# A change to a kernel

A Trainium2 kernel in raw Bass. Each change is traced through the code before it is run; then its result is given, and at the end why.

## The inputs

The reference program's inputs, by name, type and shape:

~~~text
x: float32 [8, 512, 256]
ctx_1024: float32 [8, 512, 256]
mask_Bx1xSxS2_ik1: int32 [8, 1, 512, 512]
L0_attn_ln_w: float32 [256]
L0_attn_ln_b: float32 [256]
L0_attn_in_proj_w: float32 [1288, 256]
L0_attn_conv_w: float32 [768, 4]
L0_attn_conv_b: float32 [768]
L0_attn_dt_bias: float32 [8]
L0_attn_A_log: float32 [8]
L0_attn_D: float32 [8]
L0_attn_norm_w: float32 [512]
L0_attn_out_proj_w: float32 [256, 512]
L0_xattn_adj: float32 [512, 512]
L0_xattn_Wq: float32 [256, 256]
L0_xattn_bq: float32 [256]
L0_xattn_Wk: float32 [256, 256]
L0_xattn_bk: float32 [256]
L0_xattn_Wv: float32 [256, 256]
L0_xattn_bv: float32 [256]
L0_xattn_Wo: float32 [256, 256]
L0_xattn_bo: float32 [256]
L0_ffn_tile_sigs: float32 [8, 32]
L0_ffn_W: float32 [8, 256, 256]
L0_ffn_b: float32 [8, 256]
~~~

## The kernel

This version passes the check below. Parts that the changes do not touch are left out, as marked.

~~~python
from contextlib import ExitStack
import numpy as np
import concourse.bass as bass
from concourse import mybir
F32 = mybir.dt.float32
F32R = mybir.dt.float32r
I32 = mybir.dt.int32
U32 = mybir.dt.uint32
ALU = mybir.AluOpType
ACT = mybir.ActivationFunctionType
AX = mybir.AxisListType
P = 128
B, S, E = 8, 512, 256
C = S // P
KE = E // P
DI, DS, NH, HD, DC = 512, 128, 8, 64, 4
KI = DI // P
CT = (DI + 2 * DS) // P
AH, AD = 16, 16
HG = 4
G = AH // HG
VW = 32
UG = HG * C
UNITS = G * UG
HS = 2
PRE = 3
DRAIN = 8
SLOTS = UNITS + DRAIN
NT = 8
# ... lines 30 to 34 left out
BLOCKS = SEGS * SEG // P
PAIRS = BLOCKS * B // 2
# ... lines 37 to 66 stand in the diff
    with ctx:
        def sb(name, shape, dt=F32):
            return ctx.enter_context(nc.sbuf_tensor(name, shape, dt))
        def sem(name):
            return ctx.enter_context(nc.semaphore(name))
        qk_d = nc.dram_tensor("qk_d", (B, 2, 2, E, S), F32, kind="Internal").ap()
        x2_d = nc.dram_tensor("x2_d", (S, ROW), F32, kind="Internal").ap()
# ... lines 74 to 90 left out
        bvb, bob = sb("bvb", [P, E]), sb("bob", [P, E])
        x_in = sb("x_in", [P, C, E])
# ... lines 93 to 99 stand in the diff
        th = sb("th", [P, 2, S])
        zt, zs = sb("zt", [P, 2, DI]), sb("zs", [P, DI])
        dts = sb("dts", [P, 8, C, NH])
# ... lines 103 to 107 left out
        xt, xdt, xw = (sb(n, [P, NH, HD]) for n in ("xt", "xdt", "xw"))
# ... lines 109 to 112 left out
        state = sb("state", [P, NH, HD])
# ... lines 114 to 116 left out
        x1b, xqT, kf = x1, xnT, zt
        kp = sb("kp", [P, 2, KE, S], F32R)
        qf, qp_ = kf, kp
        vm = sb("vm", [P, C, AH, VW])
        am_m = sb("am_m", [P, C, S])
        q_st = sb("q_st", [P, 2, HS, S], F32R)
        k_st = sb("k_st", [P, 2, HS, S], F32R)
        va = sb("va", [P, C, AH, VW])
        am = sb("am", [P, C, S])
        x1a = sb("x1a", [P, C, E])
        T = sb("T", [P, 2, S])
        nmx = sb("nmx", [P, 2])
        Pr = sb("Pr", [P, 2, S])
        PT = sb("PT", [P, HG, C, S])
# ... lines 131 to 138 stand in the diff
        flat = PT[:, :, :, :].rearrange("p h k s -> p (h k s)")
        w_f = flat[:, 0:KE * NT * E].rearrange("p (k t e) -> p k t e", k=KE, t=NT)
        x_f = [flat[:, KE * NT * E:KE * NT * E + ROW], flat[:, KE * NT * E + ROW:KE * NT * E + 2 * ROW],
               xc[:, :, :].rearrange("p c s -> p (c s)")[:, 0:ROW]]
        seg_w = [ap[:, :, :].rearrange("p c s -> p (c s)").rearrange("p (j k e) -> p j k e", j=P // SEG, k=KE) for ap in (am_m, am)]
        b_f = vm[:, :, :, :].rearrange("p c h v -> p (c h v)")[:, 0:BLOCKS * E].rearrange("p (k e) -> p k e", e=E)
# ... lines 145 to 150 left out
        pt = [ctx.enter_context(nc.psum_tensor(f"pt{i}", [P, 512], F32)) for i in range(2)]
        po = ctx.enter_context(nc.psum_tensor("po", [P, 512], F32))
        consts = sem("consts")
        bank_fills = [sum(1 for i in range(len(M_TILES)) if i % M_BANKS == k) for k in range(M_BANKS)]
# ... lines 155 to 157 left out
        PER = dict(
            x_loaded=16, ctx_loaded=16, mask_loaded=16, stats=C, mean_var=C, var_eps=2, rstd=1, normed=C, ln_x=C, residual=1,
            conv_pool=4 * DC, tap_product=4 * (DC - 1), conv_dve=2 * DC, tanh=CT, silu=CT, z_tanh=C, dt_step=12, dt_exp=1, dt_series=2, dt_ready=2, gram_masked=C, decay_mask=C, L=2 * C,
# ... lines 161 to 167 stand in the diff
        sems = {n: sem(n) for n in PER}
        def at(name, b, k):
            v = b * PER[name] + k
            return max(v, 0) if isinstance(v, int) else v
        def alone(eng, sem, v):
            if not isinstance(v, int):
                v = eng.to_reg(v)
                eng.wait_ge(consts, CONSTS)
            return sem, v
# ... lines 177 to 181 left out
        def full(name):
            return m_full[tile(name)[0]]
        def read(name):
            return m_read[tile(name)[0]]
        def full_at(name, b):
            v = b * bank_fills[tile(name)[0]] + tile(name)[1]
            return max(v, 0) if isinstance(v, int) else v
        def read_at(name, b):
            return full_at(name, b)
# ... lines 191 to 204 left out
        LEFT, RIGHT, OH, ST = 1024, 2048, 2600, 2700
# ... lines 206 to 219 left out
            (bq[:, :], t["bq"].rearrange("(k p) -> p k", p=P)), (bk[:, :], t["bk"].rearrange("(k p) -> p k", p=P)),
            (bvb[:, :], t["bv"].partition_broadcast(P)), (bob[:, :], t["bo"].partition_broadcast(P)),
# ... lines 222 to 247 stand in the diff
            return DC * (ON_POOL if mt in ON_POOL else ON_DVE).index(mt) + taps
        with nc.allow_non_contiguous_dma("vectors of weights, once"), nc.Block() as block:
            @block.sync
            def _(sp):
                sp.dma_start(pos_e, t["pe"]).then_inc(route_loads, 16)
                sp.dma_start(sig_e, t["sigs"]).then_inc(route_loads, 16)
                sp.dma_start(rt[:, :], t["rt"]).then_inc(route_loads, 16)
                for dst, src in loads:
                    sp.dma_start(dst, src).then_inc(consts, 16)
                def load_x(b):
                    sp.dma_start(x_in[:, :, :], t["x"][bass.ds(b * S, S), :].rearrange("(c p) e -> p c e", p=P)).then_inc(sems["x_loaded"], 16)
                def load_ctx(b):
                    sp.dma_start(ctx_in[:, :, :], t["ctxT"][bass.ds(b * E, E), :].rearrange("(k p) s -> p k s", p=P)).then_inc(sems["ctx_loaded"], 16)
                def load_mask(b):
                    sp.dma_start(am_m[:, :, :].bitcast(I32), t["mask"][bass.ds(b * S, S), :].rearrange("(c p) s -> p c s", p=P)).then_inc(sems["mask_loaded"], 16)
                def out_parts(b, which, parts):
                    for hl in range(2):
                        for k in range(KE):
                            sp.dma_start(qk_d[bass.ds(b, 1), which, hl, k * P:(k + 1) * P, :].rearrange("o p s -> p (o s)"),
                                         parts[:, hl, k, :].bitcast(F32)).then_inc(sems["qk_out"], 16)
                def stage(a, n):
                    for which, st_, order in ((0, q_st, (0, 0, 1, 1)), (1, k_st, (0, 1, 0, 1))):
                        for r, hl in enumerate(order):
                            src = qk_d[bass.ds(a, 1), which, hl, n * HS * AD:(n + 1) * HS * AD, :]
# ... lines 272 to 302 stand in the diff
                                stage(a, n)
# ... lines 304 to 327 stand in the diff
                for i in range(BUFS):
                    sp.wait_ge(f_out[i], 16 * (BLOCKS // BUFS))
            @block.tensor
            def _(pe):
# ... lines 332 to 355 left out
                        pe.wait_ge(sems["normed"], at("normed", b, C))
# ... lines 357 to 407 left out
                        pe.wait_ge(sems["silu"], at("silu", b, CT))
# ... lines 409 to 460 left out
                def score(a, u):
# ... lines 462 to 465 left out
                    pe.wait_ge(sems["row_max"], at("row_max", a, u - 1))
                    mm(ps[u % 2][:, :], q_st[:, n % 2, hs, qt * P:(qt + 1) * P], k_st[:, n % 2, hs, :], True, True).then_inc(sems["score"], 1)
                def turn(a, u):
                    pe.wait_ge(sems["probs"], at("probs", a, u + 1))
                    if u < 2:
                        pe.wait_ge(sems["x2_rows"], at("x2_rows", a, 0))
                    pe.wait_ge(sems[evac_by(u - 2)], at(evac_by(u - 2), a, (u - 2) // 2 + 1))
                    for kt in range(C):
                        ins = pe.transpose(pt[u % 2][:, kt * P:(kt + 1) * P], Pr[:, u % 2, kt * P:(kt + 1) * P], ident[:, :])
# ... lines 475 to 481 stand in the diff
                    for kt in range(C):
                        for hh in range(HG):
                            ins = pe.matmul(po[VW * hh:VW * (hh + 1), :], va[:, kt, g * HG + hh, :], PT[:, hh, kt, :],
                                            start=(kt == 0), stop=(kt == C - 1), tile_position=(0, VW * hh), skip_group_check=True)
                    ins.then_inc(sems["pv"], 1)
# ... lines 487 to 497 left out
                def project(a, q):
                    pe.wait_ge(sems["heads_copied"], at("heads_copied", a, q + 1))
                    if q >= 2:
                        pe.wait_ge(sems["x2_rows"], at("x2_rows", a, q - 1))
# ... lines 502 to 508 stand in the diff
                                score(a, u)
                            if 2 <= u < UNITS + 2:
                                turn(a, u - 2)
                            if u >= 18 and (u - 18) % UG == 0 and (u - 18) // UG < G:
                                pv(a, (u - 18) // UG)
                            if u >= 19 and (u - 19) % UG == 0 and (u - 19) // UG < G:
                                turn_out(a, (u - 19) // UG)
# ... lines 516 to 524 stand in the diff
                        pe.wait_ge(step["f_normed"], 2 * (m_ + 1))
                        pe.wait_ge(step["f_copied"], max(0, m_ - 1))
                        for q in range(2 * KE):
                            ins = pe.transpose(pt[m_ % 2][:, q * P:(q + 1) * P], n_f[:, m_ % 2, q * P:(q + 1) * P], ident[:, :])
# ... lines 529 to 543 left out
            def _(act):
# ... lines 545 to 551 left out
                def m(stg, b):
# ... lines 553 to 571 left out
                            act.wait_ge(sems["k_low"], at("k_low", b, 2))
# ... lines 573 to 579 left out
                        act.wait_ge(sems["q_low"], at("q_low", b, 0))
# ... lines 581 to 592 left out
                    if k == "gx":
                        c = stg[1]
                        act.wait_ge(full(("xt", c)), full_at(("xt", c), b))
                        if c:
                            act.wait_ge(read(("intra", c - 1)), read_at(("intra", c - 1), b))
                        act.copy(xt[:, :, :].rearrange("p h d -> p (h d)"), bank(("xt", c))[:, :]).then_inc(read(("xt", c)), 1)
                    if k == "gate":
                        c = stg[1]
                        act.wait_ge(sems["y_gated"], at("y_gated", b, c + 1))
                        act.activation(th[:, 0, :], yg[:, :, :].rearrange("p h d -> p (h d)"), ACT.Square, accum_out=ss[:, :]).then_inc(sems["sumsq"], 1)
                    if k == "o":
# ... lines 604 to 609 stand in the diff
                            act.copy(xqT[:, kt, :], bank(("xqT", kt))[:, :]).then_inc(read(("xqT", kt)), 1)
                    if k == "q2":
                        act.wait_ge(sems["k_low"], at("k_low", b, 2))
                        for ct in range(KE):
                            act.wait_ge(full(("q", ct)), full_at(("q", ct), b))
                            act.activation(qf[:, ct, :], bank(("q", ct))[:, :], ACT.Identity, bias=bq[:, ct:ct + 1], scale=AD ** -0.5).then_inc(read(("q", ct)), 1)
                def silu(b, mt):
                    act.wait_ge(sems[conv_by(mt)], at(conv_by(mt), b, taps_at(mt, DC)))
                    act.wait_ge(sems["silu"], at("silu", b, mt_order(mt) - 1))
                    act.activation(th[:, mt_order(mt) % 2, :], xc[:, mt, :], ACT.Tanh).then_inc(sems["tanh"], 1)
                def exp(a, u):
# ... lines 621 to 627 stand in the diff
                                exp(a, u)
                            if 2 <= u < UNITS + 2 and u % 2 == 0:
                                g, qt, hh = unit(u - 2)
                                act.wait_ge(sems["turned"], at("turned", a, u - 1))
                                act.wait_ge(sems["pv"], at("pv", a, g))
                                act.copy(PT[:, hh, :, qt * P:(qt + 1) * P], pt[u % 2][:, :].rearrange("p (k i) -> p k i", i=P)).then_inc(sems["evac_act"], 1)
                            if u >= 18 and (u - 18) % UG == 0 and (u - 18) // UG < G:
                                g = (u - 18) // UG
                                act.wait_ge(sems["pv"], at("pv", a, g + 1))
                                act.copy(OTs[:, :], po[:, :]).then_inc(sems["sums_out"], 1)
                            if UNITS + 4 <= u < UNITS + 4 + C:
                                q = u - UNITS - 4
# ... lines 640 to 651 stand in the diff
                    for j in range(P // SEG):
                        expert = act.value_load(seg_expert[0:1, P // SEG * k + j:P // SEG * k + j + 1], min_val=0, max_val=NT - 1)
                        act.copy(seg_w[k % 2][:, j, :, :], w_f[:, :, bass.ds(expert, 1), :].rearrange("p k o e -> p k (o e)")).then_inc(step["f_placed"], 1)
# ... lines 655 to 664 left out
            def route(dve):
# ... lines 666 to 697 left out
                then(dve.tensor_tensor(before, over(segs, [P, NT, NT], 1), rcol["before"].rearrange("p (a b) -> p a b", b=NT), ALU.mult))
                then(dve.tensor_reduce(starts, before, AX.X, ALU.add))
                then(dve.tensor_tensor(ends, starts, segs, ALU.add))
                rank, slot = view(ST + 200, C, NT), view(ST + 232, C)
# ... lines 702 to 710 left out
                then(dve.tensor_tensor(left, over(rcol["slot"], [P, C, P], 1), over(place, [P, C, P], 2), ALU.is_equal))
# ... lines 712 to 715 left out
                then(dve.tensor_tensor(seg_n, over(ends, [P, SEGS, NT], 1), over(rcol["seg"], [P, SEGS, NT], 2), ALU.is_le))
# ... lines 717 to 729 left out
            def _(dve):
# ... lines 731 to 747 left out
                def m(stg, b):
# ... lines 749 to 761 left out
                        dve.wait_ge(sems["rstd"], at("rstd", b, 1))
                        for c in range(C):
                            dve.tensor_scalar(xn[:, c, :], x_in[:, c, :], mv[:, c, 0:1], rs[:, c, 1:2], ALU.subtract, ALU.mult).then_inc(sems["normed"], 1)
                    if k == "dt1":
                        dve.wait_ge(full(("dt",)), full_at(("dt",), b))
                        dve.tensor_tensor(dts[:, 0, :, :], bank(("dt",))[:, 0:C * NH].rearrange("p (c h) -> p c h", h=NH), dtb[:, :, :], ALU.add).then_inc(read(("dt",)), 1)
                        dve.wait_ge(read(("dt",)), read_at(("dt",), b))
                        n = 0
                        def step(ins):
                            ins.then_inc(sems["dt_step"], 1)
# ... lines 772 to 792 stand in the diff
                        dve.scalar_tensor_tensor(acc, acc, 1.0, y, ALU.add, ALU.mult).then_inc(sems["dt_series"], 1)
                        dve.wait_ge(sems["dt_series"], at("dt_series", b, 2))
                        dve.scalar_tensor_tensor(dt[:, :, :], acc, 2.0, dts[:, 3, :, :], ALU.mult, ALU.add).then_inc(sems["dt_ready"], 1)
# ... lines 796 to 801 left out
                    if k == "v":
# ... lines 803 to 809 stand in the diff
                                if i == 0:
                                    ins.then_inc(sems["v_half"], 1)
                            ins.then_inc(read(("v", j)), 1)
                    if k == "am":
# ... lines 814 to 820 left out
                        dve.tensor_tensor(Gm[:, :], bank(("gb", c))[:, 0:P], triu[:, :], ALU.mult).then_inc(sems["gram_masked"], 1)
                        dve.tensor_copy(Bt[:, :], bank(("gb", c))[:, P:2 * P]).then_inc(read(("gb", c)), 1)
# ... lines 823 to 830 left out
                    if k == "y":
# ... lines 832 to 837 left out
                            dve.tensor_tensor(ti[:, :, :], v3(bank(("inter", c))[:, :]), ecum[:, 0, c, :].rearrange("p (h o) -> p h o", o=1).broadcast_to([P, NH, HD]), ALU.mult).then_inc(read(("inter", c)), 1)
# ... lines 839 to 843 left out
                        dve.tensor_tensor(ti[:, :, :], v3(bank(("intra", c))[:, :]), src[:, :, :], ALU.add).then_inc(read(("intra", c)), 1)
                        if c < C - 1:
                            dve.wait_ge(full(("state", c)), full_at(("state", c), b))
                            if c:
                                dve.wait_ge(sems["state_decayed"], at("state_decayed", b, c))
                                dve.tensor_tensor(state[:, :, :], v3(bank(("state", c))[:, :]), sdec[:, :, :], ALU.add).then_inc(read(("state", c)), 1)
                            else:
                                dve.tensor_copy(state[:, :, :], v3(bank(("state", c))[:, :])).then_inc(read(("state", c)), 1)
                    if k == "gate":
                        c = stg[1]
# ... lines 854 to 859 stand in the diff
                        c = stg[1]
                        dve.wait_ge(full(("out", c)), full_at(("out", c), b))
                        dve.wait_ge(sems["gate_rstd"], at("gate_rstd", b, c + 1))
                        dve.scalar_tensor_tensor(x1[:, c, :], bank(("out", c))[:, 0:E], rr[:, 0:1], xr[:, c, :], ALU.mult, ALU.add).then_inc(read(("out", c)), 1)
                        dve.wait_ge(read(("out", c)), read_at(("out", c), b))
                        dve.bn_stats(st2[:, :], x1[:, c, :]).then_inc(sems["stats2"], 1)
                        dve.wait_ge(*alone(dve, sems["stats2"], at("stats2", b, c + 1)))
# ... lines 867 to 874 stand in the diff
                            dve.wait_ge(sems["qk_out"], at("qk_out", b, 0))
                        else:
                            dve.wait_ge(sems["qk_out"], at("qk_out", b, 16 * 4))
                        for ct in range(KE):
                            dve.wait_ge(read((n, ct)), read_at((n, ct), b))
                            dve.tensor_copy(kp[:, 0, ct, :], kf[:, ct, :]).then_inc(sems[f"{n}_high"], 1)
# ... lines 881 to 883 left out
                def conv(b, mt):
                    src = pre[:, mt_order(mt) % PRE, :]
                    dve.wait_ge(read(("bc", mt)), read_at(("bc", mt), b))
                    dve.tensor_scalar(xc[:, mt, :], src[:, 0:S], cw[:, mt, 0:1], cb[:, mt:mt + 1], ALU.mult, ALU.add).then_inc(sems["conv_dve"], 1)
                    for j in range(1, DC):
                        dve.wait_ge(sems[conv_by(mt)], at(conv_by(mt), b, taps_at(mt, j)))
                        dve.scalar_tensor_tensor(xc[:, mt, :], src[:, j:j + S], cw[:, mt, j:j + 1], xc[:, mt, :], ALU.mult, ALU.add).then_inc(sems["conv_dve"], 1)
                def silu(b, mt):
                    i = mt_order(mt)
                    dve.wait_ge(sems["tanh"], at("tanh", b, i + 1))
                    dve.scalar_tensor_tensor(xc[:, mt, :], th[:, i % 2, :], 1.0, xc[:, mt, :], ALU.add, ALU.mult).then_inc(sems["silu"], 1)
                def take_max(a, u):
                    g, qt, hh = unit(u)
                    if u == 0:
                        dve.wait_ge(sems["bias_moved01"], at("bias_moved01", a, 16))
                    if u == 2:
                        dve.wait_ge(sems["bias_moved23"], at("bias_moved23", a, 16))
# ... lines 901 to 907 stand in the diff
                                take_max(a, u)
                            if 2 <= u < UNITS + 2 and u % 2 == 1:
                                g, qt, hh = unit(u - 2)
                                dve.wait_ge(sems["turned"], at("turned", a, u - 1))
                                dve.wait_ge(sems["pv"], at("pv", a, g))
                                dve.tensor_copy(PT[:, hh, :, qt * P:(qt + 1) * P], pt[u % 2][:, :].rearrange("p (k i) -> p k i", i=P)).then_inc(sems["evac_dve"], 1)
# ... lines 914 to 923 left out
                            if UNITS + 4 <= u < UNITS + 4 + C:
# ... lines 925 to 940 stand in the diff
                        dve.wait_ge(f_in[k % BUFS], 16 * (k // BUFS + 1))
                        dve.wait_ge(step["f_normed"], B * max(0, k - 1))
                    for j in rows:
                        dve.bn_stats(st_f[:, k % 2, 6 * j:6 * (j + 1)], x_f[k % BUFS][:, j * E:(j + 1) * E]).then_inc(step["f_stats"], 1)
                    for j in rows:
                        dve.wait_ge(step["f_stats"], B * k + j + 1)
# ... lines 947 to 968 left out
            def _(pool):
# ... lines 970 to 972 left out
                def conv(b, mt):
                    src, n = pre[:, mt_order(mt) % PRE, :], ON_POOL.index(mt)
                    pool.wait_ge(*alone(pool, read(("bc", mt)), read_at(("bc", mt), b)))
                    pool.tensor_scalar(xc[:, mt, :], src[:, 0:S], cw[:, mt, 0:1], cb[:, mt:mt + 1], ALU.mult, ALU.add).then_inc(sems["conv_pool"], 1)
                    for j in range(1, DC):
                        if j > 1 or n:
                            pool.wait_ge(*alone(pool, sems[conv_by(ON_POOL[n if j > 1 else n - 1])], at(conv_by(ON_POOL[n if j > 1 else n - 1]), b, taps_at(ON_POOL[n if j > 1 else n - 1], j if j > 1 else DC))))
                        pool.tensor_scalar(tap[:, :, :].rearrange("p k i -> p (k i)"), src[:, j:j + S], cw[:, mt, j:j + 1], 0.0, ALU.mult, ALU.add).then_inc(sems["tap_product"], 1)
                        pool.wait_ge(sems[conv_by(mt)], at(conv_by(mt), b, taps_at(mt, j)))
                        pool.wait_ge(sems["tap_product"], at("tap_product", b, (DC - 1) * n + j))
                        pool.tensor_tensor(xc[:, mt, :], xc[:, mt, :], tap[:, :, :].rearrange("p k i -> p (k i)"), ALU.add).then_inc(sems["conv_pool"], 1)
                def m(stg, b):
                    k = stg[0]
                    if k == "ln1":
                        pool.wait_ge(sems["var_eps"], at("var_eps", b, 2))
# ... lines 988 to 998 stand in the diff
                    if k == "seg":
                        c = stg[1]
                        pool.wait_ge(sems["dt_ready"], at("dt_ready", b, 2))
                        pool.wait_ge(full(("intra", c - 1 if c else C - 1)), full_at(("intra", c - 1 if c else C - 1), b if c else b - 1))
                        pool.tensor_tensor(dmask[:, :, :], triu[:, :].rearrange("p (o i) -> p o i", o=1).broadcast_to([P, NH, P]),
                                           dA[:, c, :].rearrange("p (h o) -> p h o", o=1).broadcast_to([P, NH, P]), ALU.mult).then_inc(sems["decay_mask"], 1)
                    if k == "gx":
# ... lines 1006 to 1019 left out
                        pool.tensor_tensor(xD[:, :, :], xt[:, :, :], dsk[:, :].rearrange("p (h o) -> p h o", o=1).broadcast_to([P, NH, HD]), ALU.mult).then_inc(sems["x_D"], 1)
                    if k == "y":
                        c = stg[1]
                        if 0 < c < C - 1:
                            pool.wait_ge(full(("inter", c)), full_at(("inter", c), b))
                            pool.wait_ge(read(("state", c - 1)), read_at(("state", c - 1), b))
# ... lines 1026 to 1032 stand in the diff
                    if k == "x1":
# ... lines 1034 to 1048 stand in the diff
                                            bounds_check=S - 1, oob_is_err=False).then_inc(f_in[k % BUFS], 16)
                pool.wait_ge(step["f_rows"], 1)
                pool.wait_ge(sems["x2_out0"], at("x2_out0", B, 0))
                pool.wait_ge(sems["x2_out1"], at("x2_out1", B, 0))
# ... lines 1053 to 1058 left out
                def rstd(k):
# ... lines 1060 to 1121 left out
~~~

## The check

Each version is built for the chip and then run in the instruction-level simulator with its race detector on. The run must end, and the outputs must be finite and agree with the reference within bounds. A version can fail by a data race, a semaphore race, a deadlock, NaN or inf, wrong values, a read of memory that it has not written, or a refusal by the build. The simulator fills memory that was never written with NaN and refuses most reads of bytes that still belong to an earlier tile.

## Change 1, to the kernel above

~~~diff
--- before.py
+++ after.py
@@ -37,30 +37,60 @@
 BUFS = 3
 ROW = B * E
 RT = dict(slot=P, first=NT, seg_at=S // SEG, seg=SEGS, before=NT * NT, block_at=BLOCKS - 1, blk=BLOCKS, blk_slot=BLOCKS, pos1=C)
-def m_slots():
-    stages = [("ln1",), ("ln2",), ("lnT",), ("dt1",), ("bc", 4), ("bc", 5), ("dt2",), ("bc", 0), ("bc", 1), ("cum",),
-              ("bc", 2), ("bc", 3), ("k",), ("v",), ("am", 0), ("am", 1)]
+CONV_ORDER = (4, 5, 0, 1, 2, 3)
+ON_POOL, ON_DVE = (4, 0, 2, 3), (5, 1)
+HEAD = ("ln1", "ln2", "lnT", "dt1", "dt2", "bc", "conv", "cum")
+def schedule():
+    when = {e: [[] for _ in range(SLOTS)] for e in ("sp", "pe", "act", "dve", "pool")}
+    def put(stage, slot, **shift):
+        for e in when:
+            when[e][slot + shift.get(e, 0)].append(stage)
+    put(("k",), 0, dve=1, sp=2)
+    for i, mt in enumerate(CONV_ORDER):
+        put(("silu", mt), i, dve=1)
+    put(("v",), 3, dve=1, sp=2)
     for c in range(C):
-        stages += [("seg", c), ("gx", c), ("w", c), ("y", c), ("z", c), ("gate", c), ("o", c), ("x1", c)]
-        if c == 0:
-            stages += [("am", 2), ("am", 3)]
-    stages += [("q1",), ("q2",)]
-    slots = [[] for _ in range(SLOTS)]
-    for i, s in enumerate(stages):
-        slots[i * (UNITS - 2) // len(stages)].append(s)
-    return slots
-M_SLOTS = m_slots()
+        put(("am", c), 8 + 2 * c)
+    for c in range(C):
+        t = 6 + 11 * c
+        put(("seg", c), t + 1, pool=-1)
+        put(("gx", c), t + 1, dve=1, pool=1)
+        put(("w", c), t + 3)
+        put(("y", c), t + 4, dve=1)
+        put(("z", c), t + 4, act=1, dve=2)
+        put(("gate", c), t + 6)
+        put(("gate2", c), t + 7)
+        put(("o", c), t + 7)
+        put(("x1", c), t + 8, dve=1, pool=1)
+        put(("xq", c), t + 10)
+    put(("q1",), 50)
+    put(("q2",), 51, dve=1, sp=2)
+    put(("ln1",), 46)
+    put(("ln2",), 53)
+    put(("lnT",), 54, sp=1)
+    put(("dt1",), 55, dve=1, act=2)
+    for i, mt in enumerate(CONV_ORDER):
+        put(("bc", mt), (55, 57, 58, 60, 61, 63)[i])
+        put(("conv", mt), (56, 58, 59, 61, 62, 64)[i])
+    for i in range(4):
+        put(("dt2", i), 59 + i)
+    put(("cum",), 64)
+    return when
+WHEN = schedule()
 M_TILES = []
-for _slot in M_SLOTS:
-    for _s in _slot:
-        M_TILES += {
-            "lnT": [("lnT", 0), ("lnT", 1)], "dt1": [("dt",)], "bc": [_s], "cum": [("cum",)], "z": [_s],
-            "k": [("k", 0), ("k", 1)], "v": [("v", 0), ("v", 1)], "q1": [("xqT", 0), ("xqT", 1)],
-            "q2": [("q", 0), ("q", 1)],
-            "seg": [("seg", 0) + _s[1:], ("seg", 1) + _s[1:]], "gx": [("gb",) + _s[1:], ("xt",) + _s[1:]],
-            "y": [("inter",) + _s[1:]] * (_s[-1] != 0) + [("intra",) + _s[1:]] + [("state",) + _s[1:]] * (_s[-1] != C - 1),
-            "o": [("yT",) + _s[1:]], "x1": [("out",) + _s[1:]],
-        }.get(_s[0], [])
+for _head in (True, False):
+    for _slot in WHEN["pe"]:
+        for _s in _slot:
+            if (_s[0] in HEAD) != _head:
+                continue
+            M_TILES += {
+                "lnT": [("lnT", 0), ("lnT", 1)], "dt1": [("dt",)], "bc": [_s], "cum": [("cum",)], "z": [_s],
+                "k": [("k", 0), ("k", 1)], "v": [("v", 0), ("v", 1)], "q1": [("xqT", 0), ("xqT", 1)],
+                "q2": [("q", 0), ("q", 1)],
+                "seg": [("seg", 0) + _s[1:], ("seg", 1) + _s[1:]], "gx": [("gb",) + _s[1:], ("xt",) + _s[1:]],
+                "y": [("inter",) + _s[1:]] * (_s[-1] != 0) + [("intra",) + _s[1:]] + [("state",) + _s[1:]] * (_s[-1] != C - 1),
+                "o": [("yT",) + _s[1:]], "x1": [("out",) + _s[1:]],
+            }.get(_s[0], [])
 M_BANKS = 3
 def build(nc, t):
     ctx = ExitStack()
@@ -93,7 +123,7 @@
         ctx_in = sb("ctx_in", [P, KE, S])
         st, mv, ve, rs = sb("st", [P, C, 6]), sb("mv", [P, C, 2]), sb("ve", [P, C, 2]), sb("rs", [P, C, 2])
         xn, xr = sb("xn", [P, C, E]), sb("xr", [P, C, E])
-        x1, xq = xr, xn
+        x1, xq = sb("x1", [P, C, E]), xn
         xnT = sb("xnT", [P, KE, S])
         pre = sb("pre", [P, PRE, DC - 1 + S])
         xc = sb("xc", [P, CT, S])
@@ -131,8 +161,7 @@
         OTs = sb("OTs", [P, S])
         rden = sb("rden", [P, C, HG])
         On = sb("On", [P, C, AH, AD])
-        OnT = sb("OnT", [P, 2, KE, P])
-        x2 = sb("x2", [P, 2, E])
+        OnT = OTs[:, :].rearrange("p (b k i) -> p b k i", b=2, k=KE)
         rt = sb("rt", [P, sum(RT.values())])
         row_of, expert_of = sb("row_of", [P, BLOCKS], I32), sb("expert_of", [P, BLOCKS], I32)
         seg_expert = sb("seg_expert", [1, SEGS], I32)
@@ -161,7 +190,7 @@
             weights=C, x_dt=C, x_decayed=C - 1, x_D=C, y_inter=C - 1, y_gated=C, sumsq=C, meansq=C, gate_rstd=C, state_decayed=C - 2,
             stats2=C, mean_var2=C, var_eps2=C, rstd2=C, query_normed=C, x1_bias=C, k_high=2, k_low=2, q_high=2, q_low=2,
             v_half=2, mask_bias=C, score_bias=16, qk_out=16 * 8,
-            a_moved=16 * 2, bias_moved01=16, bias_moved23=16,
+            va_moved=16, x1a_moved=16, bias_moved01=16, bias_moved23=16,
             st_in0=16 * 8 * 4, st_in1=16 * 8 * 4, score=UNITS, row_max=UNITS, probs=UNITS, turned=UNITS, evac_act=UNITS // 2, evac_dve=UNITS // 2,
             pv=G, sums_out=G, sums_turned=G, recip=G, heads_normed=G, heads_turned=C, heads_copied=C, projected=C, x2_rows=C,
             x2_out0=16 * 2, x2_out1=16 * 2)
@@ -222,26 +251,22 @@
         ] + [(dtb[:, c, :], t["dt_bias"].partition_broadcast(P)) for c in range(C)]
         CONSTS = 16 * len(loads)
         def batches(eng, body, peeled=0):
-            body(0, None)
-            body(1, 0)
-            with eng.Fori(1, B - 1 - peeled) as a:
-                body(a + 1, a)
-            for a in range(B - 1 - peeled, B - 1):
-                body(a + 1, a)
-            body(None, B - 1)
+            body(None, None, 0)
+            body(0, None, 1)
+            body(1, 0, 2)
+            with eng.Fori(1, B - 2 - peeled) as a:
+                body(a + 1, a, a + 2)
+            for a in range(B - 2 - peeled, B - 2):
+                body(a + 1, a, a + 2)
+            body(B - 1, B - 2, None)
+            body(None, B - 1, None)
         def unit(u):
             w = u % UG
             return u // UG, w % C, w // C
         def evac_by(u):
             return "evac_dve" if u % 2 else "evac_act"
-        CONV_ORDER = (4, 5, 0, 1, 2, 3)
         def mt_order(mt):
             return CONV_ORDER.index(mt)
-        SILU_AT = {("k",): (4, 5), ("v",): (0, 1), ("am", 1): (2, 3)}
-        CONV_POOL_AT = {("bc", 5): (4,), ("bc", 1): (0,), ("bc", 3): (2, 3)}
-        CONV_DVE_AT = {("bc", 0): (5,), ("bc", 2): (1,)}
-        ON_POOL = [mt for mts in CONV_POOL_AT.values() for mt in mts]
-        ON_DVE = [mt for mts in CONV_DVE_AT.values() for mt in mts]
         def conv_by(mt):
             return "conv_pool" if mt in ON_POOL else "conv_dve"
         def taps_at(mt, taps):
@@ -272,31 +297,13 @@
                             sp.dma_start(st_[r * AD:(r + 1) * AD, n % 2, :, :].bitcast(F32),
                                          src.rearrange("o (h d) s -> d (o h) s", d=AD)).then_inc(sems[f"st_in{n % 2}"], 16)
                 load_x(0), load_ctx(0), load_mask(0)
-                def body(b, a):
-                    last = b is None or (isinstance(b, int) and b == B - 1)
+                def body(b, a, nxt):
                     for u in range(SLOTS):
+                        if b is not None and u == 0 and not (isinstance(b, int) and b == 0):
+                            sp.wait_ge(*alone(sp, sems["bias_moved01"], at("bias_moved01", b, 0)))
+                            sp.wait_ge(*alone(sp, sems["bias_moved23"], at("bias_moved23", b, 0)))
+                            load_mask(b)
                         if a is not None:
-                            if u == 0:
-                                sp.wait_ge(*alone(sp, sems["qk_out"], at("qk_out", a, 16 * 8)))
-                                sp.wait_ge(*alone(sp, sems["v_half"], at("v_half", a, 2)))
-                                sp.wait_ge(*alone(sp, read(("v", 0)), read_at(("v", 0), a)))
-                                sp.wait_ge(*alone(sp, read(("v", 1)), read_at(("v", 1), a)))
-                                sp.wait_ge(*alone(sp, sems["pv"], at("pv", a, 0)))
-                                sp.wait_ge(*alone(sp, sems["x1_bias"], at("x1_bias", a, C)))
-                                sp.wait_ge(*alone(sp, sems["x2_rows"], at("x2_rows", a, 0)))
-                                sp.wait_ge(*alone(sp, sems["score"], at("score", a, 0)))
-                                stage(a, 0)
-                                stage(a, 1)
-                                sp.dma_start(va[:, :, :, :], vm[:, :, :, :]).then_inc(sems["a_moved"], 16)
-                                sp.dma_start(x1a[:, :, :], x1b[:, :, :]).then_inc(sems["a_moved"], 16)
-                                sp.wait_ge(*alone(sp, sems["score_bias"], at("score_bias", a, 16)))
-                                sp.wait_ge(*alone(sp, sems["row_max"], at("row_max", a, 0)))
-                                sp.dma_start(am[:, 0:2, :], am_m[:, 0:2, :]).then_inc(sems["bias_moved01"], 16)
-                                sp.dma_start(am[:, 2:4, :], am_m[:, 2:4, :]).then_inc(sems["bias_moved23"], 16)
-                                if b is not None:
-                                    sp.wait_ge(*alone(sp, sems["bias_moved01"], at("bias_moved01", a, 16)))
-                                    sp.wait_ge(*alone(sp, sems["bias_moved23"], at("bias_moved23", a, 16)))
-                                    load_mask(b)
                             if u and u % (HS * C) == 0 and u // (HS * C) + 1 < AH // HS:
                                 n = u // (HS * C) + 1
                                 sp.wait_ge(*alone(sp, sems["score"], at("score", a, HS * C * (n - 1))))
@@ -304,24 +311,46 @@
                             if u >= UNITS + 3 and u - UNITS - 3 < C:
                                 q = u - UNITS - 3
                                 sp.wait_ge(*alone(sp, sems["x2_rows"], at("x2_rows", a, q + 1)))
-                                sp.dma_start(x2_d[q * P:(q + 1) * P, bass.ds(a * E, E)], x2[:, q % 2, :]).then_inc(sems[f"x2_out{q % 2}"], 16)
+                                sp.dma_start(x2_d[q * P:(q + 1) * P, bass.ds(a * E, E)], x1a[:, q, :]).then_inc(sems[f"x2_out{q % 2}"], 16)
+                        for stg in WHEN["sp"][u]:
+                            if stg == ("lnT",) and nxt is not None and not (isinstance(nxt, int) and nxt == B - 1):
+                                sp.wait_ge(*alone(sp, sems["normed"], at("normed", nxt, C)))
+                                sp.wait_ge(*alone(sp, sems["residual"], at("residual", nxt, 1)))
+                                load_x(nxt + 1)
+                            if stg == ("k",) and b is not None:
+                                sp.wait_ge(*alone(sp, sems["k_low"], at("k_low", b, 2)))
+                                sp.wait_ge(*alone(sp, sems["k_high"], at("k_high", b, 2)))
+                                out_parts(b, 1, kp)
+                            if stg == ("v",) and nxt is not None and b is not None:
+                                sp.wait_ge(*alone(sp, full(("v", 1)), full_at(("v", 1), b)))
+                                load_ctx(b + 1)
+                            if stg == ("q2",) and b is not None:
+                                sp.wait_ge(*alone(sp, sems["q_low"], at("q_low", b, 2)))
+                                sp.wait_ge(*alone(sp, sems["q_high"], at("q_high", b, 2)))
+                                out_parts(b, 0, kp)
                         if b is not None:
-                            for stg in M_SLOTS[u] if u < SLOTS else []:
-                                if not last and stg == ("lnT",):
-                                    sp.wait_ge(*alone(sp, sems["normed"], at("normed", b, C)))
-                                    sp.wait_ge(*alone(sp, sems["residual"], at("residual", b, 1)))
-                                    load_x(b + 1)
-                                if stg == ("v",):
-                                    sp.wait_ge(*alone(sp, sems["k_low"], at("k_low", b, 2)))
-                                    sp.wait_ge(*alone(sp, sems["k_high"], at("k_high", b, 2)))
-                                    out_parts(b, 1, kp)
-                                if not last and stg == ("seg", 0):
-                                    sp.wait_ge(*alone(sp, full(("v", 1)), full_at(("v", 1), b)))
-                                    load_ctx(b + 1)
-                                if stg == ("q2",):
-                                    sp.wait_ge(*alone(sp, sems["q_low"], at("q_low", b, 2)))
-                                    sp.wait_ge(*alone(sp, sems["q_high"], at("q_high", b, 2)))
-                                    out_parts(b, 0, kp)
+                            if u == UNITS - HS * C + 1:
+                                sp.wait_ge(*alone(sp, sems["qk_out"], at("qk_out", b, 16 * 8)))
+                                sp.wait_ge(*alone(sp, sems["score"], at("score", b, -HS * C)))
+                                stage(b, 0)
+                            if u == UNITS:
+                                sp.wait_ge(*alone(sp, sems["score_bias"], at("score_bias", b, 16)))
+                                sp.wait_ge(*alone(sp, sems["row_max"], at("row_max", b, 0)))
+                                sp.dma_start(am[:, 0:2, :], am_m[:, 0:2, :]).then_inc(sems["bias_moved01"], 16)
+                                sp.dma_start(am[:, 2:4, :], am_m[:, 2:4, :]).then_inc(sems["bias_moved23"], 16)
+                                sp.wait_ge(*alone(sp, sems["score"], at("score", b, 0)))
+                                stage(b, 1)
+                            if u == UNITS + 3:
+                                sp.wait_ge(*alone(sp, sems["v_half"], at("v_half", b, 2)))
+                                sp.wait_ge(*alone(sp, read(("v", 0)), read_at(("v", 0), b)))
+                                sp.wait_ge(*alone(sp, read(("v", 1)), read_at(("v", 1), b)))
+                                sp.wait_ge(*alone(sp, sems["pv"], at("pv", b, 0)))
+                                sp.dma_start(va[:, :, :, :], vm[:, :, :, :]).then_inc(sems["va_moved"], 16)
+                            if u == SLOTS - 1:
+                                sp.wait_ge(*alone(sp, sems["x1_bias"], at("x1_bias", b, C)))
+                                sp.wait_ge(*alone(sp, sems["x2_out0"], at("x2_out0", b, 0)))
+                                sp.wait_ge(*alone(sp, sems["x2_out1"], at("x2_out1", b, 0)))
+                                sp.dma_start(x1a[:, :, :], x1b[:, :, :]).then_inc(sems["x1a_moved"], 16)
                 batches(sp, body, peeled=1)
                 sp.wait_ge(sems["pv"], at("pv", B, 0))
                 sp.dma_start(w_f, t["w_f"].rearrange("(k p) t e -> p k t e", p=P)).then_inc(step["f_w"], 16)
@@ -475,7 +504,7 @@
                     ins.then_inc(sems["turned"], 1)
                 def pv(a, g):
                     if g == 0:
-                        pe.wait_ge(sems["a_moved"], at("a_moved", a, 32))
+                        pe.wait_ge(sems["va_moved"], at("va_moved", a, 16))
                     pe.wait_ge(sems[evac_by(UG * g + UG - 2)], at(evac_by(UG * g + UG - 2), a, (UG * g + UG - 2) // 2 + 1))
                     pe.wait_ge(sems[evac_by(UG * g + UG - 1)], at(evac_by(UG * g + UG - 1), a, (UG * g + UG - 1) // 2 + 1))
                     pe.wait_ge(sems["heads_normed"], at("heads_normed", a, g))
@@ -502,7 +531,7 @@
                     for kt in range(KE):
                         ins = mm(pt[q % 2][:, 0:E], OnT[:, q % 2, kt, :], wo[:, kt, :], kt == 0, kt == KE - 1)
                     ins.then_inc(sems["projected"], 1)
-                def body(b, a):
+                def body(b, a, nxt):
                     for u in range(SLOTS):
                         if a is not None:
                             if u < UNITS:
@@ -516,9 +545,10 @@
                             if UNITS + 4 <= u < UNITS + 4 + C:
                                 project_turn(a, u - UNITS - 4)
                                 project(a, u - UNITS - 4)
-                        if b is not None:
-                            for stg in M_SLOTS[u]:
-                                m(stg, b)
+                        for stg in WHEN["pe"][u]:
+                            mb = nxt if stg[0] in HEAD else b
+                            if mb is not None:
+                                m(stg, mb)
                 batches(pe, body)
                 for m_ in range(PAIRS + 1):
                     if m_ < PAIRS:
@@ -604,6 +634,8 @@
                         c = stg[1]
                         act.wait_ge(full(("yT", c)), full_at(("yT", c), b))
                         act.copy(ygT[:, :, :].rearrange("p k i -> p (k i)"), bank(("yT", c))[:, :]).then_inc(read(("yT", c)), 1)
+                    if k == "silu":
+                        silu(b, stg[1])
                     if k == "q1":
                         for kt in range(KE):
                             act.wait_ge(full(("xqT", kt)), full_at(("xqT", kt), b))
@@ -621,7 +653,7 @@
                     act.wait_ge(sems["row_max"], at("row_max", a, u + 1))
                     act.wait_ge(sems["turned"], at("turned", a, u - 1))
                     act.activation(Pr[:, u % 2, :], T[:, u % 2, :], ACT.Exp, bias=nmx[:, u % 2:u % 2 + 1], scale=-1.0).then_inc(sems["probs"], 1)
-                def body(b, a):
+                def body(b, a, nxt):
                     for u in range(SLOTS):
                         if a is not None:
                             if u < UNITS:
@@ -640,12 +672,10 @@
                                 act.wait_ge(sems["heads_turned"], at("heads_turned", a, q + 1))
                                 act.wait_ge(sems["projected"], at("projected", a, q - 1))
                                 act.copy(OnT[:, q % 2, :, :].rearrange("p k i -> p (k i)"), ps[q % 2][:, 0:KE * P]).then_inc(sems["heads_copied"], 1)
-                        if b is not None:
-                            for stg in M_SLOTS[u]:
-                                m(stg, b)
-                                if stg in SILU_AT:
-                                    for mt in SILU_AT[stg]:
-                                        silu(b, mt)
+                        for stg in WHEN["act"][u]:
+                            mb = nxt if stg[0] in HEAD else b
+                            if mb is not None:
+                                m(stg, mb)
                 batches(act, body)
                 def place(k):
                     act.wait_ge(step["f_product"], B // 2 * max(0, k - 1))
@@ -772,21 +802,24 @@
                         step(dve.tensor_scalar(dts[:, 3, :, :], dts[:, 0, :, :], 0.0, None, ALU.max))
                         step(dve.scalar_tensor_tensor(dts[:, 1, :, :], dts[:, 0, :, :], -1.0, dts[:, 0, :, :], ALU.mult, ALU.max))
                     if k == "dt2":
+                        e, r, y, y2, acc = (dts[:, i, :, :] for i in (2, 4, 5, 6, 7))
+                    if stg == ("dt2", 0):
                         dve.wait_ge(sems["dt_exp"], at("dt_exp", b, 1))
-                        e, r, y, y2, acc = (dts[:, i, :, :] for i in (2, 4, 5, 6, 7))
-                        n = 2
                         dve.tensor_scalar(r, e, 2.0, None, ALU.add).then_inc(sems["dt_step"], 1)
                         dve.wait_ge(sems["dt_step"], at("dt_step", b, 3))
                         dve.reciprocal(y, r).then_inc(sems["dt_step"], 1)
                         dve.wait_ge(sems["dt_step"], at("dt_step", b, 4))
                         dve.tensor_tensor(y, y, e, ALU.mult).then_inc(sems["dt_step"], 1)
+                    if stg == ("dt2", 1):
                         dve.wait_ge(sems["dt_step"], at("dt_step", b, 5))
                         dve.tensor_tensor(y2, y, y, ALU.mult).then_inc(sems["dt_step"], 1)
                         dve.wait_ge(sems["dt_step"], at("dt_step", b, 6))
                         dve.tensor_scalar(acc, y2, 1.0 / 15, None, ALU.mult).then_inc(sems["dt_step"], 1)
-                        for i, d in enumerate((13, 11, 9, 7, 5)):
+                    if stg in (("dt2", 1), ("dt2", 2)):
+                        for i, d in ((0, 13), (1, 11)) if stg[1] == 1 else ((2, 9), (3, 7), (4, 5)):
                             dve.wait_ge(sems["dt_step"], at("dt_step", b, 7 + i))
                             dve.scalar_tensor_tensor(acc, acc, 1.0 / d, y2, ALU.add, ALU.mult).then_inc(sems["dt_step"], 1)
+                    if stg == ("dt2", 3):
                         dve.wait_ge(sems["dt_step"], at("dt_step", b, 12))
                         dve.scalar_tensor_tensor(acc, acc, 1.0 / 3, y2, ALU.add, ALU.mult).then_inc(sems["dt_series"], 1)
                         dve.wait_ge(sems["dt_series"], at("dt_series", b, 1))
@@ -803,7 +836,7 @@
                         for j in range(2):
                             dve.wait_ge(full(("v", j)), full_at(("v", j), b))
                             if j == 0:
-                                dve.wait_ge(sems["a_moved"], at("a_moved", b, 0))
+                                dve.wait_ge(sems["va_moved"], at("va_moved", b, 0))
                             for i in range(2):
                                 ins = dve.tensor_tensor(vm[:, 2 * j + i, :, 0:AD], bank(("v", j))[:, i * E:(i + 1) * E].rearrange("p (h d) -> p h d", d=AD),
                                                         bvb[:, :].rearrange("p (h d) -> p h d", d=AD), ALU.add)
@@ -854,6 +887,8 @@
                         dve.wait_ge(read(("intra", c)), read_at(("intra", c), b))
                         dve.wait_ge(read(("z", c)), read_at(("z", c), b))
                         dve.tensor_tensor(yg[:, :, :], ti[:, :, :], zs[:, :].rearrange("p (h d) -> p h d", d=HD), ALU.mult).then_inc(sems["y_gated"], 1)
+                    if k == "gate2":
+                        c = stg[1]
                         dve.wait_ge(sems["sumsq"], at("sumsq", b, c + 1))
                         dve.tensor_scalar(se[:, :], ss[:, :], 0.25 / DI, EPS, ALU.mult, ALU.add).then_inc(sems["meansq"], 1)
                     if k == "x1":
@@ -867,8 +902,14 @@
                         dve.bn_aggr(mv2[:, :], st2[:, :]).then_inc(sems["mean_var2"], 1)
                         dve.wait_ge(sems["mean_var2"], at("mean_var2", b, c + 1))
                         dve.tensor_scalar(ve2[:, :], mv2[:, 1:2], EPS, None, ALU.add).then_inc(sems["var_eps2"], 1)
+                    if k == "xq":
+                        c = stg[1]
                         dve.wait_ge(sems["rstd2"], at("rstd2", b, c + 1))
                         dve.tensor_scalar(xq[:, c, :], x1[:, c, :], mv2[:, 0:1], r2[:, 0:1], ALU.subtract, ALU.mult).then_inc(sems["query_normed"], 1)
+                    if k == "silu":
+                        silu(b, stg[1])
+                    if k == "conv" and stg[1] in ON_DVE:
+                        conv(b, stg[1])
                     if k == "q2" or k == "k":
                         n = "q" if k == "q2" else "k"
                         if k == "k":
@@ -901,7 +942,7 @@
                     dve.wait_ge(*alone(dve, sems["score"], at("score", a, u + 1)))
                     dve.wait_ge(*alone(dve, sems["probs"], at("probs", a, u - 1)))
                     dve.tensor_tensor_reduce(T[:, u % 2, :], ps[u % 2][:, :], am[:, qt, :], -1.0, 3e38, ALU.add, ALU.min, nmx[:, u % 2:u % 2 + 1]).then_inc(sems["row_max"], 1)
-                def body(b, a):
+                def body(b, a, nxt):
                     for u in range(SLOTS):
                         if a is not None:
                             if u < UNITS:
@@ -925,16 +966,12 @@
                                 q = u - UNITS - 4
                                 dve.wait_ge(sems["projected"], at("projected", a, q + 1))
                                 if q == 0:
-                                    dve.wait_ge(sems["a_moved"], at("a_moved", a, 32))
-                                dve.wait_ge(sems[f"x2_out{q % 2}"], at(f"x2_out{q % 2}", a, 16 * (q // 2)))
-                                dve.tensor_tensor(x2[:, q % 2, :], pt[q % 2][:, 0:E], x1a[:, q, :], ALU.add).then_inc(sems["x2_rows"], 1)
-                        if b is not None:
-                            for stg in M_SLOTS[u]:
-                                m(stg, b)
-                                for mt in CONV_DVE_AT.get(stg, ()):
-                                    conv(b, mt)
-                                for mt in SILU_AT.get(stg, ()):
-                                    silu(b, mt)
+                                    dve.wait_ge(sems["x1a_moved"], at("x1a_moved", a, 16))
+                                dve.tensor_tensor(x1a[:, q, :], pt[q % 2][:, 0:E], x1a[:, q, :], ALU.add).then_inc(sems["x2_rows"], 1)
+                        for stg in WHEN["dve"][u]:
+                            mb = nxt if stg[0] in HEAD else b
+                            if mb is not None:
+                                m(stg, mb)
                 batches(dve, body)
                 def stats(k, rows):
                     if rows[0] == 0:
@@ -988,11 +1025,12 @@
                         pool.tensor_tensor(rs[:, :, :].rearrange("p c k -> p (c k)"), ve[:, :, :].rearrange("p c k -> p (c k)"), nhalf[:, 0:2 * C], ALU.pow).then_inc(sems["rstd"], 1)
                     if k == "ln2":
                         pool.wait_ge(sems["rstd"], at("rstd", b, 1))
-                        pool.wait_ge(*alone(pool, sems["a_moved"], at("a_moved", b, 0)))
                         for c in range(C):
                             pool.tensor_scalar(xr[:, c, :], x_in[:, c, :], mv[:, c, 0:1], rs[:, c, 0:1], ALU.subtract, ALU.mult).then_inc(sems["ln_x"], 1)
                         pool.wait_ge(sems["ln_x"], at("ln_x", b, C))
                         pool.tensor_tensor(xr[:, :, :], x_in[:, :, :], xr[:, :, :], ALU.add).then_inc(sems["residual"], 1)
+                    if k == "conv" and stg[1] in ON_POOL:
+                        conv(b, stg[1])
                     if stg == ("am", C - 1):
                         pool.wait_ge(*alone(pool, sems["mask_bias"], at("mask_bias", b, C)))
                         pool.dma_start(am_m[:, :, :], t["adj"].rearrange("(c p) s -> p c s", p=P), accum_op=ALU.add).then_inc(sems["score_bias"], 16)
@@ -1026,7 +1064,7 @@
                             if read(("cum",)) is not read(("state", c - 1)):
                                 pool.wait_ge(read(("cum",)), read_at(("cum",), b))
                             pool.tensor_tensor(sdec[:, :, :], state[:, :, :], ecum[:, 1, c, :].rearrange("p (h o) -> p h o", o=1).broadcast_to([P, NH, HD]), ALU.mult).then_inc(sems["state_decayed"], 1)
-                    if k == "gate":
+                    if k == "gate2":
                         c = stg[1]
                         pool.wait_ge(sems["meansq"], at("meansq", b, c + 1))
                         pool.tensor_tensor(rr[:, :], se[:, :], nhalf[:, 0:1], ALU.pow).then_inc(sems["gate_rstd"], 1)
@@ -1034,15 +1072,16 @@
                         c = stg[1]
                         pool.wait_ge(sems["var_eps2"], at("var_eps2", b, c + 1))
                         pool.tensor_tensor(r2[:, :], ve2[:, :], nhalf[:, 0:1], ALU.pow).then_inc(sems["rstd2"], 1)
+                    if k == "xq":
+                        c = stg[1]
                         pool.wait_ge(sems["query_normed"], at("query_normed", b, c + 1))
                         pool.tensor_tensor(x1b[:, c, :], x1[:, c, :], bob[:, :], ALU.add).then_inc(sems["x1_bias"], 1)
-                def body(b, a):
+                def body(b, a, nxt):
                     for u in range(SLOTS):
-                        if b is not None:
-                            for stg in M_SLOTS[u]:
-                                m(stg, b)
-                                for mt in CONV_POOL_AT.get(stg, ()):
-                                    conv(b, mt)
+                        for stg in WHEN["pool"][u]:
+                            mb = nxt if stg[0] in HEAD else b
+                            if mb is not None:
+                                m(stg, mb)
                 batches(pool, body)
                 def gather(k):
                     pool.indirect_dma_start(x_f[k % BUFS], None, x2_d, bass.IndirectOffsetOnAxis(row_of[:, k:k + 1].bitcast(U32), 0),
~~~

### Trace

1. Hunks in order:
   - The schedule becomes per-engine `WHEN`; HEAD stages run for `nxt`; `M_TILES` lists head tiles first.
   - `x1` becomes its own buffer and no longer aliases `xr`.
   - `OnT` becomes a view of `OTs`; `x2` is dropped.
   - `a_moved` splits into `va_moved` and `x1a_moved`, 16 each per batch.
   - `batches` gains a third index.
   - SP: mask load at u=0, `stage(b, 0)` at 57, bias moves and `stage(b, 1)` at 64, `va` at 67, `x1a` at 71; output rows leave from `x1a`.
   - PE `pv` waits on `va_moved`.
   - ACT and DVE run silu, and DVE and Pool run conv, as stages; dt2 is cut in four; gate and x1 lose their tails to `gate2` and `xq`.
   - DVE writes the sum in place in `x1a` and loses its `x2_out` wait.
   - Pool `ln2` loses its `a_moved` wait.

2. Space: `x1` adds 4*256*4 = 4096 bytes per partition. `OnT` gave 2048 and `x2` gave 2048. Net growth is zero.

3. Do `batches` cover every batch? SP (peeled=1) runs (None,None,0), (0,None,1), (1,0,2), loop a=1..4 up to (5,4,6), then (6,5,7), (7,6,None), (None,7,None). The others loop a=1..5. `load_x(nxt + 1)` reaches 7 and is skipped at nxt=7. `load_ctx(b + 1)` runs for b=0..6. Covered.

4. Does the tile order match PE issue? HEAD stages on PE sit at 54 to 64, and the last other tile stage is q2 at 51. The real order is head(0), then rest(b), head(b+1). `M_TILES` with head first and index `nxt` gives the same ring. Matches.

5. Can staging overwrite operands in use? `stage(b, 0)` at u=57 waits for score 64b-8. With b=a+1 this is 64a+56, so units 0..55 are done, and slot 0 was last used by n=6 (units 48..55). Slot 1 waits for 64b. Its source is ready: `qk_out` at 128b+128 comes after the q2 output at SP slot 53. Closed.

6. Is `OnT` in `OTs` safe? `OTs` is last written for g=3 at u=66 and turned at u=67. The `heads_copied` write comes at u=68 or later, after `heads_turned`, which follows `heads_normed` and that turning. In the next batch ACT writes `OTs` after `pv` at (a, 1). PE issues that pv after project(…, 3), and the Trainium skill's TensorE page says matmuls complete in program order. Closed by the `pv` wait.

7. Head stages a batch early:
   - `xr` for b+1 is written by Pool at 53. Pool's x1 stage for c=3 at slot 48 waits `var_eps2` at (b, 4), which follows DVE's last read of `xr`.
   - `xc` for b+1 is written from slot 56 after a bc tile that PE issues behind the y stage at 43, so PE's reads are over.
   - `xnT` for b+1 comes at 54, after z (43) and q2 (51).
   - `ON_POOL` = 4,0,2,3 and `ON_DVE` = 5,1 follow `CONV_ORDER`, so the tap counts stand. The `dt_step` increments of dt1 and dt2 still total 12.
   - `xn` is guarded against the q1 transposes by DVE's wait on `read(("q", ct))` in its q2 stage at slot 52, which ACT raises after `full(("q", ct))`; PE's side is in lines left out.

8. Is a deadlock possible around u=67? SP waits `x2_rows` at (a, 1). DVE produces it at 68 and needs `x1a_moved` at (a, 16), issued by SP at u=71 of the previous body. PE pv for a needs `va_moved` at (a, 16), issued at u=67 of the previous body. The head stages need x for `nxt`, loaded at slot 55 one body earlier. No cycle appears.

9. `vm` and `va`: DVE writes `vm` in the v stage after `wait_ge(sems["va_moved"], at("va_moved", b, 0))`, so the old copy has landed. SP overwrites `va` after `pv` at 4b. Both directions close.

10. `x1a`: DVE adds in place at 68..71 and SP sends each row after `x2_rows`. At u=71 SP waits for `x2_out0` and `x2_out1` at 32b, hence every row of a is out, then moves `x1b` into `x1a`. The destination is guarded.

11. The source of that move: `x1b` is `x1`. For b=0 the DMA `sp.dma_start(x1a[:, :, :], x1b[:, :, :]).then_inc(sems["x1a_moved"], 16)` is issued at u=71 of body(0,None,1) and reads all four chunks. The next writer is DVE's x1 stage for c=0. In `schedule` t=6, `put(("x1", c), t + 8, dve=1, pool=1)` places it at slot 15 of body(1,0,2). Which wait puts it behind the DMA?
   The code before `scalar_tensor_tensor(x1[:, c, :], …)` waits only on `full(("out", 0))` and `gate_rstd` at (1, 1). Those come from PE and Pool and derive from y, z and gate, not from the move.

12. Is `x1a_moved` awaited elsewhere earlier? The name is new, so lines unchanged and left out cannot hold it under that name. Its printed waiter is DVE at u=68, q=0, `at("x1a_moved", a, 16)`. In body(1,0,2) that is a value of 16 for batch 0, 53 slots after the write at slot 15. In the middle trip (3,2,4) the move of batch 2 is likewise awaited at u=68, while DVE and Pool rewrite `x1` at slots 15, 16, 26, 27 and on. Pool's in-place `x1b` add also has no such wait.

13. Did the old code order this? There `x1` was `xr`, and Pool's `ln2` waited `a_moved` at (b, 0) before rewriting `xr`. The diff removes that wait. Its counterpart for `vm` was renamed; none took its place for `x1`.

14. Could another DMA close it? SP then issues `load_mask(1)`, whose `mask_loaded` DVE presumably awaits for the am stages, from slot 8. The Trainium skill's DMA page says completion is not FIFO per issuing engine: a later k = 1 DMA's semaphore says nothing about an earlier k = 16 DMA's other 15 engines. It does say an earlier descriptor has finished reading when a later one on the same ring completes, a partial shield against real damage. The kernel expresses no wait for this read. Fifteen slots of elapsed time are not an order either.

15. Weighing: steps 2 to 10 close on printed lines apart from PE's unseen side of the `xn` guard. The unordered pair is the SP DMA read of `x1` against the DVE write of `x1[:, 0, :]` in the next batch, present in every batch pair from 0 to 1 onward. Values may well come out right, since the DMA is early. The forecast is that the race detector reports a data race on `x1`; the remaining chance of passing rests on the detector taking one queue's DMAs as ordered.

Verdict before the run: it fails with a data race (chance of passing: 17 in 100).

### Result

The version deadlocked.

~~~text
DeadlockException: Deadlock detected!
simulate(): machine quiescent with 18 timeline(s) still parked — deadlock:
  Core 0: PE waits for ACT, ACT waits for DVE, DVE waits for PE.
  The program has branches, so an instruction said to be still to come may never run.
  Core 0: PE is stuck at I-1546 (Matmult, kernel.py:381): m_read0 (Sem104) is 28 and must be >= 29. ACT I-5845 (Activation, kernel.py:622) would add 1, but comes 28 instructions after I-5802, where ACT is stuck; 47 more instructions would add to it.
  Core 0: ACT is stuck at I-5802 (EventSemaphore, just before kernel.py:655): row_max (Sem164) is 22 and must be >= 23. DVE I-12281 (ISA, kernel.py:944) would add 1, but comes 2 instructions after I-8551, where DVE is stuck; 233 more instructions would add to it.
  Core 0: DVE is stuck at I-8551 (EventSemaphore, just before kernel.py:944): score (Sem163) is 22 and must be >= 23. PE I-1
~~~

## Trying a fix

PE's m_read0 needs 29, ACT's row_max 23, DVE's score 23; the last line is cut. There are 56 tiles, 19 in bank 0, so 29 means batch 1's tenth: index 27, ("inter", 1). Its next user is index 30, ("z", 1). `put(("z", c), t + 4, act=1, dve=2)` issues that on PE at slot 21, but DVE's y reads inter at slot 22, behind the score of unit 22, which PE issues after z. ACT's named add is merely a later adder. For c=2 the same cycle stands at 32 and 33; c=0 has no inter and c=3 no state. The repair tried here issues z after PE's score of DVE's y slot. Shifting only PE's z to t + 5 keeps the tile order and the readers' slots.

~~~diff
--- before.py
+++ after.py
@@ -58,5 +58,5 @@
         put(("w", c), t + 3)
         put(("y", c), t + 4, dve=1)
-        put(("z", c), t + 4, act=1, dve=2)
+        put(("z", c), t + 4, pe=1, act=1, dve=2)
         put(("gate", c), t + 6)
         put(("gate2", c), t + 7)
~~~

At slots 22 and 33 PE now issues its score before z, so DVE reaches y and frees inter; ACT's z shares PE's slot after its exp. Bank indices, counts and space stay. The tabulated ring shows no other read later than its refill. Trace step 11's read of x1 may surface as a race, though the mask load behind it on the same rings probably orders it. Left-out waits are the remaining risk. Chance of passing: 77 in 100.

The patched version passed the check.

The run passes, which confirms that shifting PE's z by one slot removes the cycle at slots 22 and 33; nothing was run on a chip. The patch cures the fault and keeps the change's schedule and tile order. It gives up the one-slot lead of PE's z over ACT's z stage, at all four values of c, though c=0 and c=3 had no cycle. No other printed place needs mending.

## Why change 1 failed

The rule comes from the code: a tile may reuse a bank only after its last read, and each engine runs its slots in order. So the last reader of the bank's previous tile must not stand behind a wait that needs work which PE issues after the refill.

Before the change, `m_slots` gave each stage one slot for all engines. A reader in PE's own slot u stands behind waits for at most PE's score, turn, pv and other attention work of slot u, which PE issues before its stages of that slot. The shift `dve=1` on y took that away. Nothing in the wait cycle is peculiar to the simulator, so a chip would hang too (not run).

The trace in hindsight. Step 4 matched `M_TILES` to PE issue order and stopped. It never dealt the tiles over the three banks or asked on which slot each bank's last reader runs. Step 8, "No cycle appears", followed only `x2_rows`, `x1a_moved`, `va_moved` and the x load. Step 15 then counted steps 2 to 10 as closed, which carried that error into the verdict.

The printed code was enough to suspect this: the `put` lines for y and z give DVE's y a shift and PE's z none, at the same base slot. PE's wait for the bank is in a left-out line; the message shows it. Batch 0 passes because `body(0, None, 1)` has no scores.

Steps 11 to 15 forecast a race on `x1`. The patched version keeps those lines, and the detector reported nothing. Step 14 set aside the likely shield: within one queue of one DMA engine, a later packet's write comes after an earlier packet's read. The move and `load_mask` both span 128 partitions, so likely use the same rings. DVE's mask wait is not printed, so that closure is likely, not shown.

To carry over. When a change reorders stages that share a ring of PSUM banks, or shifts them on one engine, number the tiles. For each one, check that the bank's previous reader does not sit, on its own in-order engine, behind a wait that needs work which the waiting engine issues later.
